# A change to a kernel

A Trainium2 kernel in Tile. Each change is traced through the code before it is run; then its result is given, and at the end why.

## The inputs

From the reference program:

~~~python
kernel_name = 'mk_metaformer_d4_conv_nchw128_50a030'
~~~

The reference program's inputs, by name, type and shape:

~~~text
x: float32 [4, 128, 64, 64]
L0_conv_w_reduce: float32 [32, 128]
L0_conv_b_reduce: float32 [32]
L0_conv_w_span: float32 [392, 32]
L0_conv_b_span: float32 [392]
L0_ffn_W: float32 [128, 128]
L0_ffn_V: float32 [128, 128]
L0_ffn_gamma: float32 [128]
L0_ffn_beta: float32 [128]
L1_conv_w_off: float32 [18, 128, 3, 3]
L1_conv_b_off: float32 [18]
L1_conv_w_mod: float32 [9, 128, 3, 3]
L1_conv_b_mod: float32 [9]
L1_conv_weight: float32 [128, 128, 3, 3]
L1_conv_bias: float32 [128]
L1_ffn_gate_w: float32 [64, 128]
L1_ffn_gate_b: float32 [64]
L1_ffn_weight1: float32 [64, 129, 512]
L1_ffn_weight2: float32 [64, 513, 128]
L2_conv_reweight: float32 [124, 128, 3, 3]
L2_conv_conv_w: float32 [4, 128, 3, 3]
L2_ffn_gate_w: float32 [64, 128]
L2_ffn_gate_b: float32 [64]
L2_ffn_weight1: float32 [64, 129, 512]
L2_ffn_weight2: float32 [64, 513, 128]
L3_conv_w_qkv: float32 [384, 128]
L3_conv_w_out: float32 [128, 128]
L3_conv_b_out: float32 [128]
L3_ffn_router_w: float32 [128, 8]
L3_ffn_router_b: float32 [8]
L3_ffn_expert_w: float32 [8, 128, 128]
L3_ffn_expert_b: float32 [8, 128]
~~~

## The kernel

This version passes the check below. Parts that the changes do not touch are left out, as marked.

~~~python
from contextlib import ExitStack
from functools import partial
import concourse.bass as bass
import concourse.tile as tile
from concourse import mybir
from concourse.masks import make_identity
from concourse._compat import with_exitstack
F32 = mybir.dt.float32
BF16 = mybir.dt.bfloat16
I32 = mybir.dt.int32
U32 = mybir.dt.uint32
AF = mybir.ActivationFunctionType
ALU = mybir.AluOpType
AX = mybir.AxisListType
PSUM = bass.MemoryType.PSUM
ENG = mybir.EngineType
ORDERED = {ENG.PE, ENG.Activation, ENG.DVE, ENG.Pool}
P = 128
B, H, W = 4, 64, 64
N = H * W
CH = 512
NCH = N // CH
ROWS = CH // W
NT = N // P
class Net:
    def __init__(self, tc, ins, out, const, xs):
# ... lines 27 to 29 left out
        self.ident = const.tile([P, P], F32, name="ident")
        make_identity(nc, self.ident)
        self.cent = const.tile([P, P], F32, name="cent")
        nc.vector.tensor_scalar_add(self.cent, self.ident, -1.0 / P)
        self.ewin = const.tile([P, 63], F32, name="ewin")
# ... lines 35 to 37 left out
        for e in (1e-5, 1e-6):
            t = const.tile([P, 1], F32, name=f"eps{len(self.eps)}")
            nc.vector.memset(t, e)
            self.eps[e] = t
    def row_of_ones(self, n, j):
        return self.ident[0:n, j : j + 1].to_broadcast([n, P])
    def chunk(self, b, c):
        return self.xs[:, b, c * CH : (c + 1) * CH]
    def layernorm(self, batches, eps, dst, sb, ps, banks=2, deep=1):
        self.centred(batches, eps, dst, sb, ps, banks, deep)()
    def centred(self, batches, eps, dst, sb, ps, banks=2, deep=1):
# ... lines 49 to 51 left out
        pv = ps.tile([P, CH], F32, name="ln_var", tag="pv", bufs=deep)
        squares = []
        for j, (b, c) in enumerate(todo):
            pd = ps.tile([P, CH], F32, name="ln_d", tag="pd", bufs=banks)
# ... lines 56 to 58 left out
            sq = sb.tile([P, CH], F32, name="ln_sq", tag="ln_sq", bufs=4)
# ... lines 60 to 71 left out
        rstd = sb.tile([P, CH], F32, name="ln_rstd", tag="ln_rstd", bufs=deep)
        nc.scalar.activation(rstd, pv, AF.Sqrt, bias=self.eps[eps])
        nc.vector.reciprocal(rstd, rstd)
        def scaled():
            for j, (b, c) in enumerate(todo):
                rows = slice(32 * (j % 4), 32 * (j % 4) + 32)
                own = 32 * (j % 4) + j // 4
                pb = ps.tile([P, CH], F32, name="ln_r", tag="pd", bufs=banks)
# ... lines 80 to 89 left out
    def normed(self, b, eps, dst, sb, bank):
# ... lines 91 to 93 left out
        def variances(r):
            for q in range(4):
                nc.tensor.matmul(
                    pv[32 * q : 32 * q + 32],
                    self.ewin[:, 31 - r : 63 - r],
                    squares[4 * r + q],
                    start=r == 0,
                    stop=r == 1,
                )
        for c in range(NCH):
# ... lines 104 to 107 left out
            sq = sb.tile([P, CH], F32, name="ln_sq", tag="ln_sq", bufs=6)
# ... lines 109 to 114 left out
        rstd = sb.tile([P, CH], F32, name="ln_rstd", tag="ln_rstd")
# ... lines 116 to 129 left out
def as_shape(t, like):
    return t.rearrange("p (r w) -> p r w", w=W) if len(like.shape) == 3 else t
def padded_pair(net, pool, pad, name):
    side = H + 2 * pad
    out = []
    for i in range(2):
        t = pool.tile([P, side, side], F32, name=f"{name}{i}", bufs=1)
        net.nc.gpsimd.memset(t, 0.0)
        out.append(t)
    return out
def involution(net):
    tc, nc, ins = net.tc, net.nc, net.ins
    K, DIL, PAD, CR = 7, 2, 6, 32
    SIDE = H + 2 * PAD
    TAPS, BLOCKS = 4, 4
    UNITS = 2 * K
    BAND = 16
    SEEN = BAND + 2 * PAD
    SPAN = BAND * W
    EXTRA = DIL * (TAPS - 1)
    with ExitStack() as ctx:
        dram = ctx.enter_context(tc.tile_pool(name="inv_dram", bufs=1, space=bass.MemoryType.DRAM))
        image = dram.tile([B, P, SIDE * SIDE + EXTRA], F32, name="inv_image")
        reds = dram.tile([B, P, N], F32, name="inv_reds")
        held = ctx.enter_context(tc.tile_pool(name="inv_in", bufs=2))
        wspan = held.tile([P, UNITS * BLOCKS * TAPS * 2], F32, name="wspan", bufs=1)
        bias = held.tile([P, UNITS, BLOCKS], F32, name="bspan", bufs=1)
        def load(band):
            b, r = divmod(band, H // BAND)
            seen = held.tile([P, BLOCKS, SEEN * SIDE], F32, name="inv_seen", tag="inv_seen")
            red = held.tile([P, SPAN], F32, name="inv_red", tag="inv_red")
# ... lines 161 to 170 left out
        with tc.tile_pool(name="inv_a", bufs=2) as sb, tc.tile_pool(name="inv_a_ps", bufs=2, space=PSUM) as ps:
            wred = sb.tile([P, TAPS, CR], F32, name="wred", bufs=1)
            bred = sb.tile([P, 1], F32, name="bred", bufs=1)
# ... lines 174 to 176 left out
            zero = sb.tile([P, PAD * SIDE + EXTRA], F32, name="inv_zero", bufs=1)
# ... lines 178 to 181 left out
            rows = [
                [sb.tile([P, ROWS, SIDE], F32, name=f"inv_rows{i}_{c}", bufs=1) for c in range(NCH)]
# ... lines 184 to 195 left out
            def inside(b, c):
                return rows[b % 2][c][:, :, PAD : PAD + W]
            second = net.centred([0], 1e-6, inside, sb, ps, 4, 2)
            for b in range(B):
# ... lines 200 to 202 left out
                for c in range(NCH):
# ... lines 204 to 208 left out
                    pr = ps.tile([P, CH], F32, name="inv_pr", tag="pr")
# ... lines 210 to 216 left out
                    rd = sb.tile([P, CH], F32, name="inv_rd", tag="inv_rd")
# ... lines 218 to 221 left out
        sb = ctx.enter_context(tc.tile_pool(name="inv", bufs=2))
        ps = ctx.enter_context(tc.tile_pool(name="inv_ps", bufs=1, space=PSUM))
        wtap = sb.tile([P, UNITS * BLOCKS * TAPS * 2, 16], F32, name="wtap", bufs=1)
        nc.vector.tensor_copy(wtap, wspan.unsqueeze(2).to_broadcast(list(wtap.shape)))
        wtap = wtap.rearrange("p (u n m) c -> p u n (m c)", u=UNITS, n=BLOCKS)
        fold = sb.tile([P, CR], F32, name="inv_fold", bufs=1)
# ... lines 228 to 230 left out
        def make(unit, seen, red, n):
# ... lines 232 to 234 left out
            for blk in (2 * n, 2 * n + 1):
                pk = ps.tile([P, 2, CH], F32, name="inv_pk", tag="pk", bufs=3)
# ... lines 237 to 248 left out
                prod = sb.tile([P, 2, CH], F32, name="inv_prod", tag="inv_prod", bufs=8)
# ... lines 250 to 264 left out
            return prods
        def add(unit, po, prods, h):
            m = P - CR * (unit % 2)
            for blk, prod in enumerate(prods):
                nc.tensor.matmul(
                    po[CR * blk : CR * (blk + 1), h, :],
                    fold[0:m],
                    prod[0:m, h, :],
                    start=unit == 0,
                    stop=unit == UNITS - 1,
                )
        with tc.manual_schedule(engines=ORDERED):
            before = None
            for band in range(B * H // BAND):
                b, r = divmod(band, H // BAND)
                seen, red = loaded.pop(0)
                po = ps.tile([P, 2, CH], F32, name="inv_out", tag="out")
# ... lines 282 to 296 left out
def recurrence(net):
    tc, nc, ins = net.tc, net.nc, net.ins
    with (
        tc.tile_pool(name="rnn", bufs=1) as sb,
        tc.tile_pool(name="rnn_y", bufs=3) as yp,
        tc.tile_pool(name="rnn_ps", bufs=2, space=PSUM) as ps,
    ):
        w = sb.tile([P, P], F32, name="rnn_w")
        nc.sync.dma_start(w, ins["L0_ffn_W"])
        wt = sb.tile([P, P], F32, name="rnn_wt")
        nc.sync.dma_start(wt, ins["L0_ffn_Wt"])
        vt = sb.tile([P, P], F32, name="rnn_vt")
        nc.sync.dma_start(vt, ins["L0_ffn_Vt"])
        gb = sb.tile([P, 2], F32, name="rnn_gb")
        nc.sync.dma_start(gb[:, 0:1], ins["L0_ffn_gamma"])
        nc.sync.dma_start(gb[:, 1:2], ins["L0_ffn_beta"])
        xn = sb.tile([P, B, N], F32, name="rnn_xn")
        net.layernorm(range(B), 1e-5, lambda b, c: xn[:, b, c * CH : (c + 1) * CH], sb, ps, 3)
        stats = sb.tile([P, B * NCH, nc.vector.BN_STATS_DIM], F32, name="rnn_stats")
        for j in range(B * NCH):
            b, c = divmod(j, NCH)
            pw = ps.tile([P, CH], F32, name="rnn_pw", tag="pd", bufs=3)
            nc.tensor.matmul(pw, wt, xn[:, b, c * CH : (c + 1) * CH], start=True, stop=True)
            nc.vector.bn_stats(stats[:, j, :], pw)
        mv = sb.tile([P, nc.vector.BN_AGGR_DIM], F32, name="rnn_mv")
        nc.vector.bn_aggr(mv, stats.rearrange("p j s -> p (j s)"))
        scale = sb.tile([P, 1], F32, name="rnn_scale")
# ... lines 324 to 326 left out
        shift = sb.tile([P, 1], F32, name="rnn_shift")
# ... lines 328 to 330 left out
        pt = ps.tile([P, CH], F32, name="rnn_pt", tag="pd", bufs=3)
        nc.tensor.transpose(pt[:, 0:P], w, net.ident)
        nc.vector.tensor_copy(wt, pt[:, 0:P])
        LEN, WARM, MOST, BLK = 64, 20, 1.05, 4
        SEGS = N // LEN
        PAIR = B // 2
        pt = ps.tile([P, CH], F32, name="rnn_vv", tag="pd", bufs=3)
        nc.tensor.matmul(pt[:, 0:P], vt, vt, start=True, stop=True)
        norm = sb.tile([P, 1], F32, name="rnn_norm")
        nc.vector.tensor_reduce(norm, pt[:, 0:P], AX.X, ALU.add, apply_absolute_value=True)
        pt = ps.tile([P, CH], F32, name="rnn_nt", tag="pd", bufs=3)
        nc.tensor.transpose(pt[0:1, 0:P], norm, net.ident)
        beyond = sb.tile([1, 2], F32, name="rnn_beyond")
# ... lines 344 to 347 left out
        flag = sb.tile([1, 1], I32, name="rnn_flag")
        nc.vector.tensor_copy(flag, beyond[:, 1:2])
        ends = [sb.tile([P, PAIR, SEGS + 1], F32, name=f"rnn_ends{g}") for g in range(2)]
# ... lines 351 to 353 left out
        sums = net.xs.rearrange("p b (s t) -> p t b s", t=LEN)
        def inputs(t, g):
            py = ps.tile([P, BLK, PAIR, SEGS], F32, name=f"rnn_py{g}", tag=f"py{g}", bufs=2)
            nc.tensor.matmul(
                py, wt, toks[:, t : t + BLK, g * PAIR : (g + 1) * PAIR, :], start=True, stop=True
            )
            return py
        def sweep(first, add, starts):
            last = list(starts)
            py = [inputs(first, g) for g in range(2)]
            for t0 in range(first, LEN, BLK):
                ys = [
                    yp.tile([P, BLK, PAIR, SEGS], F32, name=f"rnn_y{g}", tag=f"y{g}") for g in range(2)
# ... lines 367 to 384 left out
        def begin():
            return [e[:, :, 0:SEGS] for e in ends]
# ... lines 387 to 393 left out
def deformable(net):
    tc, nc, ins = net.tc, net.nc, net.ins
    KK, PAD = 9, 1
    SIDE = H + 2
    NO = 3 * KK
    Q4 = 4
    with ExitStack() as ctx:
        dram = ctx.enter_context(tc.tile_pool(name="dcn_dram", bufs=1, space=bass.MemoryType.DRAM))
        tables = [dram.tile([SIDE, SIDE, 4, P], F32, name=f"dcn_table{b}") for b in range(B)]
        one = ctx.enter_context(tc.tile_pool(name="dcn", bufs=1))
        sb = ctx.enter_context(tc.tile_pool(name="dcn_s", bufs=2))
        ps = ctx.enter_context(tc.tile_pool(name="dcn_ps", bufs=2, space=PSUM))
        woff = one.tile([P, KK, 32], F32, name="dcn_woff")
# ... lines 407 to 409 left out
        boff = one.tile([P, 1], F32, name="dcn_boff")
# ... lines 411 to 414 left out
        wk = one.tile([P, KK, P], F32, name="dcn_wk")
        nc.sync.dma_start(wk, ins["L1_conv_weight"])
        bias = one.tile([P, 1], F32, name="dcn_bias")
        nc.sync.dma_start(bias, ins["L1_conv_bias"])
        zero = one.tile([SIDE, P], F32, name="dcn_zero")
        nc.vector.memset(zero, 0.0)
        grids = []
        for axis in range(2):
            grid = one.tile([P, NT, KK], I32, name=f"dcn_grid{axis}")
# ... lines 424 to 430 left out
            t = one.tile([P, NT, KK], F32, name=f"dcn_at{axis}")
# ... lines 432 to 434 left out
        def new(name, dtype=F32):
            kept = 2 if name == "idx" or name[0] == "w" else 1
            return sb.tile([P, NT, KK], dtype, name=f"dcn_{name}", tag=f"dcn_{name}", bufs=kept)
        made = {}
        def plan(b):
            xp = pads[b % 2]
            tag = "pd" if b else "pt"
            def bank(tag=tag):
                return ps.tile([P, CH], F32, name=f"dcn_{tag}", tag=tag, bufs={"pt": 3, "pv": 1}.get(tag, 2))
            def inside(c):
                return xp[:, PAD + c * ROWS : PAD + (c + 1) * ROWS, PAD : PAD + W]
# ... lines 446 to 452 left out
            for c2 in range(NCH // 2):
                xt = sb.tile([W, 2 * ROWS, P], F32, name="dcn_xt", tag="dcn_xt")
# ... lines 455 to 468 left out
            off = sb.tile([P, NT, NO], F32, name="dcn_off", tag="dcn_off")
            for c4 in range(NCH // Q4):
# ... lines 471 to 484 left out
                om = sb.tile([P, CH], F32, name="dcn_om", tag="dcn_om")
# ... lines 486 to 496 left out
        def places(b, off):
# ... lines 498 to 534 left out
            made[b] = (tables[b].rearrange("y x q c -> (y x) (q c)"), idx, wq)
        def finish(b, c, po):
            xo = net.chunk(b, c)
            nc.vector.scalar_tensor_tensor(out=xo, in0=po, scalar=bias, in1=xo, op0=ALU.add, op1=ALU.add)
# ... lines 539 to 541 left out
        for b in range(B):
# ... lines 543 to 546 left out
            for c in range(NCH):
                po = ps.tile([P, CH], F32, name="dcn_out", tag="out")
                for k in range(KK):
                    pt = ps.tile([P, CH], F32, name="dcn_pt", tag="pt", bufs=3)
                    for i in range(4):
                        j = 4 * c + i
                        g = sb.tile([P, 4 * P], F32, name="dcn_g", tag="g", bufs=12)
# ... lines 554 to 559 left out
                        s = sb.tile([P, P], F32, name="dcn_part", tag="part", bufs=8)
# ... lines 561 to 573 left out
                    st = sb.tile([P, CH], F32, name="dcn_st", tag="st")
# ... lines 575 to 577 left out
def expert_choice(net, layer):
    tc, nc, ins = net.tc, net.nc, net.ins
    E, D, HID = 64, P, 512
    NH = HID // P
    EG = 4
    GROUPS = E // EG
    CG = P // EG
    PAIRS = B // 2
    EARLY, LATE = 3, 2
    GONE = -3.0e38
    w1, w2 = ins[f"L{layer}_ffn_weight1"], ins[f"L{layer}_ffn_weight2"]
    with ExitStack() as ctx:
        keep = ctx.enter_context(tc.tile_pool(name="moe", bufs=1))
        early = ctx.enter_context(tc.tile_pool(name="moe_w", bufs=EARLY))
        gate = keep.tile([D, E], F32, name="moe_gate")
        nc.sync.dma_start(gate, ins[f"L{layer}_ffn_gate_w"])
        gbias = keep.tile([P, 1], F32, name="moe_gbias")
        b2 = keep.tile([P, D], F32, name="moe_b2")
# ... lines 596 to 598 left out
        b1 = keep.tile([E, HID], F32, name="moe_b1")
        nc.sync.dma_start(b1, w1[:, D, :])
        b1t = keep.tile([P, NH, E], F32, name="moe_b1t")
        pooled = keep.tile([P, E, CG], F32, name="moe_pooled")
        nc.gpsimd.memset(pooled, 0.0)
        acts = [keep.tile([P, NH, EG, CG], F32, name=f"moe_act{i}") for i in range(2)]
        for t in acts:
            nc.gpsimd.memset(t, 0.0)
        FROM = E - EG
        back = keep.tile([P, PAIRS, FROM + P], F32, name="moe_back")
# ... lines 609 to 612 left out
        chosen = [keep.tile([P, N], F32, name=f"moe_chosen{i}") for i in range(PAIRS)]
        totals = [keep.tile([P, 1], F32, name=f"moe_total{i}") for i in range(PAIRS)]
        cgate = keep.tile([D, E], F32, name="moe_cgate")
        def load(g):
            wp = early if g % (EARLY + LATE) < EARLY else late
            e0 = g * EG
            t1 = wp.tile([D, EG, HID], F32, name="moe_w1", tag="w1")
            nc.sync.dma_start(t1, w1[e0 : e0 + EG, 0:D, :].rearrange("e d h -> d e h"))
            t2 = wp.tile([P, EG, NH * D], F32, name="moe_w2", tag="w2")
            nc.sync.dma_start(t2, w2[e0 : e0 + EG, 0:HID, :].rearrange("e (p i) o -> p e (i o)", i=NH))
            return t1, t2
        weights = [load(g) for g in range(EARLY)]
        with (
            tc.tile_pool(name="moe_a", bufs=2) as sb,
            tc.tile_pool(name="moe_a_ps", bufs=3, space=PSUM) as ps,
            tc.manual_schedule(engines=ORDERED),
        ):
            def bank(tag, name):
                return ps.tile([P, CH], F32, name=f"moe_{name}", tag=tag, bufs=3 if tag in "ab" else 1)
            stats = {}
            def stat(p, j):
                if j == 0:
                    stats[p] = (bank("pv", "pv"), [])
                pv, squares = stats[p]
                pd = bank("a", "pd")
                nc.tensor.matmul(pd, net.cent, net.chunk(2 * p + j // NCH, j % NCH), start=True, stop=True)
                sq = sb.tile([P, CH], F32, name="moe_sq", tag="moe_sq", bufs=6)
                nc.scalar.activation(sq, pd, AF.Square)
                squares.append(sq)
                if j % 4 == 1 and j > 4:
                    variances(p, j // 4 - 1)
            def variances(p, r):
                pv, squares = stats[p]
                for q in range(4):
                    nc.tensor.matmul(
                        pv[32 * q : 32 * q + 32],
                        net.ewin[:, 31 - r : 63 - r],
                        squares[4 * r + q],
                        start=r == 0,
                        stop=r == 3,
                    )
            rstds, turned = {}, {}
            def scales(p):
                variances(p, 3)
                rstd = sb.tile([P, CH], F32, name="moe_rstd", tag="moe_rstd")
                nc.scalar.activation(rstd, stats[p][0], AF.Sqrt, bias=net.eps[1e-5])
                rstds[p] = rstd
            def inverted(p):
                nc.vector.reciprocal(rstds[p], rstds[p])
            def turn_scales(p):
                pt = bank("a", "pr")
                for k in range(4):
                    nc.tensor.transpose(pt[:, k * P : (k + 1) * P], rstds[p][:, k * P : (k + 1) * P], net.ident)
                turned[p] = sb.tile([P, 2, NCH, 4], F32, name="moe_turned", tag="moe_turned")
                nc.vector.tensor_copy(
                    turned[p].rearrange("p i (a q) k -> p k q (i a)", q=4),
                    pt.rearrange("p (k q r) -> p k q r", q=4, r=32)[:, :, :, 0:4],
                )
# ... lines 671 to 692 left out
            def largest(p):
                top = sb.tile([P, 8], F32, name="moe_top", tag="moe_top")
                nc.vector.max(out=top, in_=chosen[p])
                neg = sb.tile([P, 1], F32, name="moe_neg", tag="moe_neg")
                nc.vector.tensor_scalar_mul(neg, top[:, 0:1], -1.0)
                tops[p] = (top, neg)
            def exponentials(p):
                exps[p] = sb.tile([P, N], F32, name="moe_exp", tag="moe_exp", bufs=1)
                nc.scalar.activation(exps[p], chosen[p], AF.Exp, bias=tops[p][1], accum_out=totals[p])
            def choose(p):
                lg = chosen[p]
                nc.vector.match_replace(out=lg, in_to_replace=tops[p][0], in_values=lg, imm_value=GONE)
                nc.vector.reciprocal(totals[p], totals[p])
                nc.vector.scalar_tensor_tensor(
                    out=lg, in0=lg, scalar=GONE, in1=exps[p], op0=ALU.is_equal, op1=ALU.mult
                )
                diags[p] = sb.tile([P, P], F32, name="moe_diag", tag="moe_diag")
                nc.vector.tensor_scalar_mul(diags[p], net.ident, totals[p])
            accs = {}
            def pool(p, t, on_scalar):
                if t == 0:
                    accs[p] = bank("acc", "acc")[:, 0 : 2 * E]
                pt = bank("b", "pt")[:, 0 : 3 * P].rearrange("p (n c) -> p n c", c=P)
                tok = slice(t * P, (t + 1) * P)
                for i in range(2):
                    nc.tensor.transpose(pt[:, 1 + i, :], net.xs[:, 2 * p + i, tok], net.ident)
                nc.tensor.matmul(pt[:, 0, :], chosen[p][:, tok], diags[p], start=True, stop=True)
                tt = sb.tile([P, 3, P], F32, name="moe_tt", tag="moe_tt", bufs=3)
                scale = turned[p][:, :, t // 4, t % 4]
                nc.scalar.copy(tt[:, 1:3, :], pt[:, 1:3, :])
                if on_scalar:
                    for i in range(2):
                        half = slice(i * E, (i + 1) * E)
                        nc.scalar.activation(tt[:, 0, half], pt[:, 0, half], AF.Copy, scale=scale[:, i : i + 1])
                else:
                    nc.vector.tensor_mul(
                        tt[:, 0, :].rearrange("p (i e) -> p i e", e=E),
                        pt[:, 0, :].rearrange("p (i e) -> p i e", e=E),
                        scale.unsqueeze(2).to_broadcast([P, 2, E]),
                    )
                return tt
            def gather(p, t, tt):
                for i in range(2):
                    half = slice(i * E, (i + 1) * E)
                    nc.tensor.matmul(
                        accs[p][:, half],
                        tt[:, 1 + i, :],
                        tt[:, 0, half],
                        start=t == 0 and i == 0,
                        stop=t == NT - 1 and i == 1,
                    )
            def centre(p):
                raw = sb.tile([P, 2 * E], F32, name="moe_raw", tag="moe_raw")
                nc.scalar.copy(raw, accs[p])
                pc = bank("a", "pc")[:, 0 : 2 * E]
                nc.tensor.matmul(pc, net.cent, raw, start=True, stop=True)
                nc.vector.tensor_copy(
                    pooled[:, :, 2 * p : 2 * p + 2], pc.rearrange("p (i e) -> p e i", e=E)
                )
# ... lines 752 to 757 left out
            for i in range(NH):
                nc.tensor.transpose(pg[:, i, 0:E], b1[:, i:HID:NH], net.ident[0:E, 0:E])
            nc.vector.tensor_copy(b1t, pg[:, :, 0:E])
            for j in range(2, 2 * NCH):
# ... lines 762 to 779 left out
            for n in range(PAIRS * NT):
                p, t = divmod(n, NT)
                tt = pool(p, t, p == 0 and t > 10)
                if before:
                    gather(*before)
# ... lines 785 to 798 left out
        ob = ctx.enter_context(tc.tile_pool(name="moe_out", bufs=1))
        ots = [ob.tile([P, D], F32, name=f"moe_ot{i}") for i in range(PAIRS)]
        with (
            tc.tile_pool(name="moe_b", bufs=2) as sb,
            tc.tile_pool(name="moe_b_ps", bufs=2, space=PSUM) as ps,
            tc.tile_pool(name="moe_w_b", bufs=LATE) as late,
            tc.manual_schedule(engines=ORDERED),
        ):
            def first(g):
                e0 = g * EG
                t1, t2 = weights.pop(0) if weights else load(g)
                ph = ps.tile([P, HID], F32, name="moe_ph", tag="ph")
                for j in range(EG):
                    nc.tensor.matmul(
                        ph[j * CG : (j + 1) * CG], pooled[:, e0 + j, :], t1[:, j, :], start=True, stop=True
                    )
                hs = sb.tile([P, HID], F32, name="moe_hs", tag="hs")
                nc.scalar.copy(hs, ph)
                return hs, t2
            def turn(g, hs):
                e0 = g * EG
                pt = ps.tile([P, NH, EG, CG], F32, name="moe_pt2", tag="pt2")
                for i in range(NH):
                    nc.tensor.transpose(pt[:, i].rearrange("p j k -> p (j k)"), hs[:, i:HID:NH], net.ident)
                hid = sb.tile([P, NH, EG, B], F32, name="moe_hid", tag="hid")
                nc.vector.tensor_add(
                    hid,
                    pt[:, :, :, 0:B],
                    b1t[:, :, e0 : e0 + EG].unsqueeze(3).to_broadcast([P, NH, EG, B]),
                )
                act = acts[g % 2]
                nc.scalar.activation(act[:, :, :, 0:B], hid, AF.Gelu)
                return act
            def second(g, act, t2):
                po = ps.tile([P, D], F32, name="moe_po", tag="po")
                for i in range(NH):
                    for j in range(EG):
                        nc.tensor.matmul(
                            po[j * CG : (j + 1) * CG],
                            act[:, i, j, :],
                            t2[:, j, i * D : (i + 1) * D],
# ... lines 840 to 842 left out
                out = sb.tile([P, D], F32, name="moe_outs", tag="outs", bufs=3)
                nc.vector.tensor_copy(out, po)
                return out
            handed = ps.tile([P, PAIRS, D], F32, name="moe_handed", tag="handed", bufs=1)
            def hand(g, out):
                for p in range(PAIRS):
                    nc.tensor.matmul(
                        handed[:, p, :],
                        back[:, p, FROM - EG * g : FROM - EG * g + P],
                        out,
                        start=g == 0 and p == 0,
                        stop=g == GROUPS - 1 and p == PAIRS - 1,
                    )
            hs, t2, act, outs = {}, {}, {}, {}
# ... lines 857 to 868 left out
        with tc.tile_pool(name="moe_c_ps", bufs=8, space=PSUM) as ps:
            for p in range(PAIRS):
                for c in range(NCH):
                    for i in range(2):
                        py = ps.tile([P, CH], F32, name="moe_py", tag="py")
                        part = slice(i * E, (i + 1) * E)
                        nc.tensor.matmul(
                            py, ots[p][part], chosen[p][part, c * CH : (c + 1) * CH], start=True, stop=True
                        )
                        xo = net.chunk(2 * p + i, c)
                        nc.vector.tensor_add(xo, xo, py)
def convolution(net):
    tc, nc, ins = net.tc, net.nc, net.ins
    KK, PAD, CLIPPED = 9, 1, 124
    with tc.tile_pool(name="conv", bufs=2) as sb, tc.tile_pool(name="conv_ps", bufs=2, space=PSUM) as ps:
        wk = sb.tile([P, KK, P], F32, name="conv_w", bufs=1)
        nc.sync.dma_start(wk[:, :, 0:CLIPPED], ins["L2_conv_reweight"])
        nc.sync.dma_start(wk[:, :, CLIPPED:P], ins["L2_conv_conv_w"])
        nc.vector.tensor_scalar(
            wk[:, :, 0:CLIPPED], wk[:, :, 0:CLIPPED], -1.0, 1.0, op0=ALU.max, op1=ALU.min
        )
        pads = padded_pair(net, sb, PAD, "conv_pad")
        for b in range(B):
            xp = pads[b % 2]
            def inside(_, c):
                return xp[:, PAD + c * ROWS : PAD + (c + 1) * ROWS, PAD : PAD + W]
            net.layernorm([b], 1e-6, inside, sb, ps, 4)
            whole = xp[:, PAD : PAD + H, PAD : PAD + W]
            nc.vector.tensor_scalar(whole, whole, -1.0, 1.0, op0=ALU.max, op1=ALU.min)
            for c in range(NCH):
                po = ps.tile([P, CH], F32, name="conv_po", tag="po")
                for k in range(KK):
                    i, j = divmod(k, 3)
                    seen = xp[:, c * ROWS + i : c * ROWS + i + ROWS, j : j + W]
                    nc.tensor.matmul(as_shape(po, seen), wk[:, k, :], seen, start=k == 0, stop=k == KK - 1)
                xo = net.chunk(b, c)
                nc.vector.tensor_add(xo, xo, po)
def attention(net):
    tc, nc, ins = net.tc, net.nc, net.ins
    HEADS, DH = 4, 32
    SCALE = DH ** (-0.5)
    QT = CH // P
    NG = B * NCH
    LEAD = 6
    with ExitStack() as ctx:
        dram = ctx.enter_context(tc.tile_pool(name="att_dram", bufs=1, space=bass.MemoryType.DRAM))
        waiting = [dram.tile([P, N], F32, name=f"att_waiting{b}") for b in range(B)]
        one = ctx.enter_context(tc.tile_pool(name="att", bufs=1))
        wo = one.tile([P, P], F32, name="att_wo")
        nc.sync.dma_start(wo, ins["L3_conv_w_out"])
        bo = one.tile([P, 1], F32, name="att_bo")
        nc.sync.dma_start(bo, ins["L3_conv_b_out"])
        ones_b = one.tile([P, P], BF16, name="att_ones_b")
        nc.vector.memset(ones_b, 1.0)
        ones_f = one.tile([P, DH], F32, name="att_ones_f")
        nc.vector.memset(ones_f, 1.0)
        ident_b = one.tile([P, P], BF16, name="att_ident_b")
        nc.vector.tensor_copy(ident_b, net.ident)
        parts = one.tile([P, QT, P], BF16, name="att_parts")
        nc.vector.memset(parts, 0.0)
        cw = one.tile([P, 3 * P], F32, name="att_cw")
        with tc.tile_pool(name="att_w", bufs=1) as wp, tc.tile_pool(name="att_w_ps", bufs=1, space=PSUM) as ps:
            wqkv = wp.tile([P, 3 * P], F32, name="att_wqkv")
            nc.sync.dma_start(wqkv, ins["L3_conv_w_qkv"])
            pw = ps.tile([P, CH], F32, name="att_pw")
            nc.tensor.matmul(pw[:, 0 : 3 * P], net.cent, wqkv, start=True, stop=True)
            nc.vector.tensor_copy(cw, pw[:, 0 : 3 * P])
        sb = ctx.enter_context(tc.tile_pool(name="att_s", bufs=2))
        ps = ctx.enter_context(tc.tile_pool(name="att_ps", bufs=1, space=PSUM))
        def bank(tag, dtype=F32):
            return ps.tile([P, CH], dtype, name=f"att_{tag}", tag=tag, bufs={"sc": 3}.get(tag, 1))
        def banks():
            return ps.tile([P, 2, CH], F32, name="att_mx", tag="mx", bufs=2)
        def new_query():
            return sb.tile([P, CH], F32, name="att_q", tag="att_q", bufs=3)
        def pair():
            return sb.tile([P, 2, CH], F32, name="att_pair", tag="att_pair", bufs=1)
        state = {}
        def project(b):
            ks = sb.tile([P, N], F32, name="att_k", tag="att_k")
            scale = sb.tile([P, CH], F32, name="att_scale", tag="att_scale", bufs=1)
            turned = sb.tile([P, NCH, QT], F32, name="att_turned", tag="att_turned")
            qs = {}
            state[b] = (ks, qs, turned)
            for c in range(0, NCH, 2):
                pd = banks()
                for i in range(2):
                    nc.tensor.matmul(pd[:, i, :], net.cent, net.chunk(b, c + i), start=True, stop=True)
                sq = pair()
                nc.scalar.activation(sq, pd, AF.Square)
                yield
                pv = banks()[:, 0, :]
                r = c // 4
                for i in range(2):
# ... lines 963 to 965 left out
                    )
                rows = slice(32 * (c % 4), 32 * (c % 4) + 64)
                if r == 0:
                    nc.vector.tensor_copy(scale[rows], pv[rows])
                else:
                    nc.vector.tensor_add(scale[rows], scale[rows], pv[rows])
                yield
            nc.scalar.activation(scale, scale, AF.Sqrt, bias=net.eps[1e-6])
            for i in range(QT):
                part = scale[:, i * P : (i + 1) * P]
                nc.vector.reciprocal(part, part)
                yield
            for c in range(0, NCH, 2):
                pb = banks()
                for i in range(2):
                    rows = slice(32 * ((c + i) % 4), 32 * ((c + i) % 4) + 32)
                    own = rows.start + c // 4
                    nc.tensor.matmul(
                        pb[:, i, :],
                        net.ident[rows, own : own + 1].to_broadcast([32, P]),
                        scale[rows],
                        start=True,
                        stop=True,
                    )
                for i in range(2):
                    pk = bank("sc")
                    nc.tensor.matmul(pk, cw[:, P : 2 * P], net.chunk(b, c + i), start=True, stop=True)
                    k = ks[:, (c + i) * CH : (c + i + 1) * CH]
                    nc.scalar.copy(k, pk)
                    nc.vector.tensor_mul(k, k, pb[:, i, :])
                q = None if b == 0 and c == 0 else pair()
                for i in range(2):
                    pq = bank("sc")
                    nc.tensor.matmul(pq, cw[:, 0:P], net.chunk(b, c + i), start=True, stop=True)
                    if q is None:
                        qs[c + i] = new_query()
                    into = qs[c + i] if q is None else q[:, i, :]
                    nc.scalar.activation(into, pq, AF.Copy, scale=SCALE)
                    nc.vector.tensor_mul(into, into, pb[:, i, :])
                if q is not None:
                    nc.sync.dma_start(waiting[b][:, c * CH : (c + 2) * CH].rearrange("p (i t) -> p i t", i=2), q)
                yield
            pt = banks()[:, 0, :]
            for k in range(QT):
                nc.tensor.transpose(pt[:, k * P : (k + 1) * P], scale[:, k * P : (k + 1) * P], net.ident)
            nc.vector.tensor_copy(
                turned.rearrange("p (r q) k -> p k q r", q=4),
# ... lines 1013 to 1015 left out
        def query(b, c):
            q = new_query()
            nc.sync.dma_start(q, waiting[b][:, c * CH : (c + 1) * CH])
            state[b][1][c] = q
        vals = {}
        def values(b, c):
            if c == 0:
                vals[b] = one.tile([P, NT, P], F32, name="att_vals", tag="att_vals")
            pv = bank("sc").rearrange("p (t c) -> p t c", c=P)
            for t in range(QT):
                tok = slice((QT * c + t) * P, (QT * c + t + 1) * P)
                nc.tensor.matmul(pv[:, t, :], net.xs[:, b, tok], cw[:, 2 * P : 3 * P], start=True, stop=True)
            nc.vector.tensor_mul(
                vals[b][:, QT * c : QT * (c + 1), :],
                pv,
                state[b][2][:, c, :].unsqueeze(2).to_broadcast([P, QT, P]),
            )
        lows = {}
        def pass_a(g):
            b, c = divmod(g, NCH)
            ks, qs, _ = state[b]
            q = qs[c]
            low = sb.tile([P, QT, HEADS], F32, name="att_low", tag="att_low")
            for t in range(QT):
                most = sb.tile([P, HEADS, NCH], F32, name="att_most", tag="att_most")
                for kc in range(NCH):
                    for half in range(2):
                        pm = banks()
                        for i in range(2):
                            h = 2 * half + i
                            r = slice(h * DH, (h + 1) * DH)
                            nc.tensor.matmul(
                                pm[:, i, :],
                                q[r, t * P : (t + 1) * P],
                                ks[r, kc * CH : (kc + 1) * CH],
                                start=True,
                                stop=True,
                            )
                        nc.vector.tensor_reduce(most[:, 2 * half : 2 * half + 2, kc], pm, AX.X, ALU.max)
                        if kc == NCH - 1 and half == 1:
                            nc.vector.tensor_reduce(low[:, t, :], most, AX.X, ALU.max, negate=True)
                            if t == QT - 1:
                                finish_a(low, pm[:, 0, 0 : QT * HEADS])
                        yield
        def finish_a(low, left):
            part = parts.rearrange("p t (h j) -> p t h j", h=HEADS)
            left = left.rearrange("p (t h) -> p t h", h=HEADS)
            nc.vector.tensor_copy(left, low)
            for j in range(3):
                nc.vector.tensor_copy(part[:, :, :, j], left)
                if j < 2:
                    nc.vector.tensor_sub(left, left, part[:, :, :, j])
        def bring(g):
            pt = bank("sc", BF16)
            for t in range(QT):
                nc.tensor.transpose(pt[:, t * P : (t + 1) * P], parts[:, t, :], ident_b)
            rows = sb.tile([P, CH], BF16, name="att_rows", tag="att_rows")
            nc.vector.tensor_copy(rows, pt)
            lows[g] = rows
        def lowered(g, h):
            r = slice(h * DH, (h + 1) * DH)
            pe = bank("sc")
            nc.tensor.matmul(pe, ones_b[r], lows[g][r], start=True, stop=False)
            return pe
        def product(block, b, t, ex, half):
            if t == 0 and half == 0:
                block["pv"] = bank("pv")
            cols = slice(half * CH // 2, (half + 1) * CH // 2)
            for h in range(HEADS):
                r = slice(h * DH, (h + 1) * DH)
                nc.tensor.matmul(
                    block["pv"][r, cols],
                    vals[b][:, t, r],
                    ex[:, h, cols],
                    start=t == 0 and half == 0,
                    stop=t == NT - 1 and half == 1,
                )
        def add_up(block, t, ex):
            name = "sum" if t % 3 == 1 else "acc"
            if t < 2:
                block[name] = sb.tile([P, HEADS, CH], F32, name=f"att_{name}", tag=f"att_{name}", bufs=2)
                if t == 1:
                    nc.sync.dma_start(block["sum"], ex)
                else:
                    nc.gpsimd.tensor_copy(block["acc"], ex)
            elif t % 3 == 1:
                nc.gpsimd.dma_start(block["sum"], ex, accum_op=ALU.add)
            else:
                nc.gpsimd.tensor_add(block["acc"], block["acc"], ex)
        def join(block):
            nc.gpsimd.dma_start(block["sum"], block["acc"], accum_op=ALU.add)
        def take(block):
            block["hidden"] = sb.tile([P, CH], F32, name="att_hidden", tag="att_hidden", bufs=1)
            nc.scalar.copy(block["hidden"], block["pv"])
        def total(block):
            po = bank("sc")
            for h in range(HEADS):
                nc.tensor.matmul(
                    po[h * DH : (h + 1) * DH], ones_f, block["sum"][:, h, :], start=True, stop=True
                )
            block["inv"] = sb.tile([P, CH], F32, name="att_inv", tag="att_inv", bufs=1)
            nc.vector.tensor_copy(block["inv"], po)
        def invert(block, i):
            part = block["inv"][:, i * P : (i + 1) * P]
            nc.vector.reciprocal(part, part)
        def scale(block):
            nc.gpsimd.tensor_mul(block["hidden"], block["hidden"], block["inv"])
        def project_out(block, g):
            po = bank("sc")
            nc.tensor.matmul(po, wo, block["hidden"], start=True, stop=True)
            xo = net.chunk(*divmod(g, NCH))
            nc.vector.scalar_tensor_tensor(out=xo, in0=po, scalar=bo, in1=xo, op0=ALU.add, op1=ALU.add)
        with tc.manual_schedule(engines=ORDERED):
            for _ in project(0):
# ... lines 1130 to 1140 left out
            def at(slot, do, *args):
                queue.setdefault(slot, []).append(partial(do, *args))
            first = lowered(0, 2)
            before = None
            for g in range(NG):
                b, c = divmod(g, NCH)
                ks, qs, _ = state[b]
                if c == 6 and b + 1 < B:
                    side = project(b + 1)
                block = {}
                for t in range(NT):
                    slot = g * NT + t
                    ex = sb.tile([P, HEADS, CH], F32, name="att_ex", tag="att_ex", bufs=5)
                    for half in range(2):
                        next(a, None)
                        heads = (2, 3) if half == 0 else (0, 1)
                        scores = (first, lowered(g, heads[1]))
                        for h, pe in zip(heads, scores):
                            r = slice(h * DH, (h + 1) * DH)
                            nc.tensor.matmul(pe, ks[r, t * P : (t + 1) * P], qs[c][r], start=False, stop=True)
                            nc.scalar.activation(ex[:, h, :], pe, AF.Exp)
                        if half == 0:
                            first = lowered(g, 0)
                        elif slot + 1 < NG * NT:
                            first = lowered(g + (t == NT - 1), 2)
                        if before:
                            product(*before, half)
                    if before:
                        of, _, ot, oe = before
# ... lines 1170 to 1172 left out
                    for do in queue.pop(slot, ()):
                        do()
                    if c == 0 and b and t % 4 == 0:
                        values(b, t // 4)
                    if t == 20 and g + 2 < NG:
                        query(*divmod(g + 2, NCH))
                    if t == NT - LEAD - 1:
# ... lines 1180 to 1182 left out
                        if ahead < NG:
# ... lines 1184 to 1186 left out
                            a = pass_a(ahead)
                    if t == NT - 3 and g + 1 < NG:
                        bring(g + 1)
                    next(side, None)
# ... lines 1191 to 1196 left out
                at(slot + 16, project_out, block, g)
            for half in range(2):
                product(*before, half)
            take(block)
            add_up(block, t, ex)
# ... lines 1202 to 1204 left out
def top2_experts(net):
    tc, nc, ins = net.tc, net.nc, net.ins
    E, Q4 = 8, 4
    QUADS = B * NCH // Q4
    with ExitStack() as ctx:
        one = ctx.enter_context(tc.tile_pool(name="top2", bufs=1))
        sb = ctx.enter_context(tc.tile_pool(name="top2_s", bufs=2))
        ps = ctx.enter_context(tc.tile_pool(name="top2_ps", bufs=2, space=PSUM))
        wr = one.tile([P, 32], F32, name="top2_wr")
        nc.sync.dma_start(wr, ins["L3_ffn_router_w"])
        br = one.tile([P, 1, E], F32, name="top2_br")
        nc.sync.dma_start(br[:, 0, :], ins["L3_ffn_router_b"].to_broadcast([P, E]))
        be = one.tile([P, Q4, P], F32, name="top2_be")
        nc.sync.dma_start(be, ins["L3_ffn_expert_b"].rearrange("r (q c) -> r q c", c=P))
        we = one.tile([P, E, P], F32, name="top2_we")
        nc.sync.dma_start(we, ins["L3_ffn_expert_w"].rearrange("e d c -> d e c"))
        number = one.tile([P, 16, E], I32, name="top2_number")
        nc.gpsimd.iota(number, pattern=[[0, 16], [1, E]], base=-E, channel_multiplier=0)
        rank = one.tile([P, 16, E], F32, name="top2_rank")
        nc.vector.tensor_scalar_mul(rank, number, -1.0)
        gates = []
        for i in range(2):
            t = one.tile([P, Q4, P], F32, name=f"top2_gates{i}")
            nc.vector.memset(t, 0.0)
            gates.append(t)
        def bank(tag):
            return ps.tile([P, CH], F32, name=f"top2_{tag}", tag=tag, bufs={"pw": 4}.get(tag, 2))
        def small(name, last=1):
            shape = [P, 16, last] if last > 1 else [P, 16]
            return sb.tile(shape, F32, name=f"top2_{name}", tag=f"top2_{name}")
        def of_token(t):
            return t.unsqueeze(2).to_broadcast([P, 16, E])
        def first_best(lg, name):
            most = small(f"most{name}")
            nc.vector.tensor_reduce(most, lg, AX.X, ALU.max)
            hit = small(f"hit{name}", E)
            nc.vector.tensor_tensor(hit, lg, of_token(most), ALU.is_equal)
            nc.vector.tensor_mul(hit, hit, rank)
            place = small(f"place{name}")
            nc.vector.tensor_reduce(place, hit, AX.X, ALU.max)
            nc.vector.tensor_tensor(hit, rank, of_token(place), ALU.is_equal)
            return most, hit
        def choose(pt, g):
            v = pt.rearrange("p (k q c) -> p k q c", k=Q4, q=Q4)
            rstd = sb.tile([P, Q4, Q4], F32, name="top2_rstd", tag="top2_rstd")
# ... lines 1250 to 1252 left out
            lg4 = lg.rearrange("p (k q) e -> p k q e", q=Q4)
            nc.vector.tensor_mul(lg4, v[:, :, :, 0:E], rstd.unsqueeze(3).to_broadcast([P, Q4, Q4, E]))
            nc.vector.tensor_add(lg, lg, br.to_broadcast([P, 16, E]))
            most0, hit0 = first_best(lg, 0)
            rest = small("rest", E)
            nc.vector.scalar_tensor_tensor(
                out=rest, in0=hit0, scalar=-3e38, in1=lg, op0=ALU.mult, op1=ALU.add
            )
            most1, hit1 = first_best(rest, 1)
# ... lines 1262 to 1272 left out
            for i in range(2):
                nc.vector.tensor_mul(
                    dst[:, 0, i], src[:, i], rstd.unsqueeze(3).to_broadcast([P, Q4, Q4, 4])
                )
                nc.vector.tensor_copy(dst[:, 1, i], src[:, i])
        made = {}
        def prepare(quad):
            b, r = divmod(quad, NCH // Q4)
            d = sb.tile([P, Q4, CH], F32, name="top2_d", tag="top2_d")
            squares = []
            for q in range(Q4):
# ... lines 1284 to 1286 left out
                sq = sb.tile([P, CH], F32, name="top2_sq", tag="top2_sq", bufs=4)
                nc.scalar.activation(sq, pd, AF.Square)
                squares.append(sq)
                if q % 2:
                    yield
            pl = bank("pd")
            rows = [slice(32 * q, 32 * q + 32) for q in range(Q4)]
            for q in range(Q4):
                nc.tensor.matmul(pl[rows[q]], wr, d[:, q, :], start=True, stop=False)
            for q in range(Q4):
                nc.tensor.matmul(pl[rows[q]], net.ewin[:, 31 - E : 63 - E], squares[q], start=False, stop=True)
            lt = sb.tile([P, CH], F32, name="top2_lt", tag="top2_lt")
            nc.scalar.copy(lt, pl)
            yield
            pt = bank("pd")
            for k in range(Q4):
                tok = slice(k * P, (k + 1) * P)
                nc.tensor.transpose(pt[:, tok], lt[:, tok], net.ident)
            g = gates[quad % 2]
            choose(pt, g)
# ... lines 1307 to 1309 left out
            for k in range(Q4):
                nc.tensor.transpose(pg[:, k * P : (k + 1) * P], g[:, k, :], net.ident)
            gt = sb.tile([P, CH], F32, name="top2_gt", tag="top2_gt")
            nc.scalar.copy(gt, pg)
            made[quad] = (d, gt)
            yield
        def gated(quad, q, i):
            d, gt = made[quad]
            out = []
            for j in range(4):
                rows = slice(32 * j, 32 * j + 32)
                own = 32 * j + 2 * q + i
                pw = bank("pw")
                nc.tensor.matmul(
                    pw, net.ident[rows, own : own + 1].to_broadcast([32, P]), gt[rows], start=True, stop=True
                )
                out.append(pw)
            for j in range(4):
                xg = sb.tile([P, CH], F32, name="top2_xg", tag="top2_xg", bufs=9)
# ... lines 1329 to 1332 left out
        with tc.manual_schedule(engines=ORDERED):
# ... lines 1334 to 1337 left out
            for n, (quad, q, i) in enumerate(halves):
                if q == 0 and i == 0 and quad + 1 < QUADS:
                    side = prepare(quad + 1)
                now, ready = ready, gated(*halves[n + 1]) if n + 1 < len(halves) else None
                if i == 0:
                    po = bank("po")
                    nc.tensor.matmul(po, be[:, q, :], made[quad][1], start=True, stop=False)
                for j in range(4):
                    nc.tensor.matmul(po, we[:, 4 * i + j, :], now[j], start=False, stop=i == 1 and j == 3)
                next(side, None)
                if i == 1:
                    b, c = divmod(quad * Q4 + q, NCH)
                    xo = net.chunk(b, c)
                    nc.vector.tensor_add(xo, xo, po)
                    nc.sync.dma_start(net.out[b, :, c * CH : (c + 1) * CH], xo)
PHASES = (
# ... lines 1354 to 1363 left out
def metaformer(ctx, tc, ins, out):
    nc = tc.nc
    const = ctx.enter_context(tc.tile_pool(name="const", bufs=1))
    xs = const.tile([P, B, N], F32, name="xs")
    for b in range(B):
        nc.sync.dma_start(xs[:, b, :], ins["x"][b])
    net = Net(tc, ins, out, const, xs)
    for phase in PHASES:
        phase(net)
# ... lines 1373 to 1375 left out
    def column(v):
        return v.reshape(-1, 1)
    def taps(v):
        return v.reshape(v.shape[0], v.shape[1], 9).transpose(1, 2, 0)
# ... lines 1380 to 1409 left out
def kernel(**inputs):
# ... lines 1411 to 1414 left out
    for name, v in laid_out(inputs).items():
        arrays[f"in_{name}"] = v
        ins[name] = nc.dram_tensor(
            f"in_{name}", v.shape, mybir.dt.from_np(v.dtype), kind="ExternalInput"
        ).ap()
    out = nc.dram_tensor("out", (B, P, N), F32, kind="ExternalOutput").ap()
# ... lines 1421 to 1425 left out
~~~

## The check

Each version is built for the chip and then run in the instruction-level simulator with its race detector on. The run must end, and the outputs must be finite and agree with the reference within bounds. A version can fail by a data race, a semaphore race, a deadlock, NaN or inf, wrong values, a read of memory that it has not written, or a refusal by the build. The simulator fills memory that was never written with NaN and refuses most reads of bytes that still belong to an earlier tile. Tile gives a tile its slot at its first write; tiles of one tag take their slots in the order in which the code first writes them, while other ready work may be reordered; a deadlock over slots is found when the kernel is built.

## Change 1, to the kernel above

~~~diff
--- before.py
+++ after.py
@@ -918,8 +918,6 @@
         nc.sync.dma_start(wo, ins["L3_conv_w_out"])
         bo = one.tile([P, 1], F32, name="att_bo")
         nc.sync.dma_start(bo, ins["L3_conv_b_out"])
-        ones_b = one.tile([P, P], BF16, name="att_ones_b")
-        nc.vector.memset(ones_b, 1.0)
         ones_f = one.tile([P, DH], F32, name="att_ones_f")
         nc.vector.memset(ones_f, 1.0)
         ident_b = one.tile([P, P], BF16, name="att_ident_b")
@@ -928,6 +926,15 @@
         nc.vector.memset(parts, 0.0)
         cw = one.tile([P, 3 * P], F32, name="att_cw")
         with tc.tile_pool(name="att_w", bufs=1) as wp, tc.tile_pool(name="att_w_ps", bufs=1, space=PSUM) as ps:
+            ones_b = []
+            for i in range(2):
+                three = wp.tile([P, 1], F32, name=f"att_three{i}")
+                nc.vector.tensor_reduce(
+                    three, net.ident.rearrange("p (h j) -> p h j", j=32)[:, :, 3 * i : 3 * i + 3], AX.XY, ALU.add
+                )
+                t = one.tile([P, P], BF16, name=f"att_ones_b{i}")
+                nc.vector.tensor_copy(t, three.to_broadcast([P, P]))
+                ones_b.append(t)
             wqkv = wp.tile([P, 3 * P], F32, name="att_wqkv")
             nc.sync.dma_start(wqkv, ins["L3_conv_w_qkv"])
             pw = ps.tile([P, CH], F32, name="att_pw")
@@ -1040,18 +1047,23 @@
                 most = sb.tile([P, HEADS, NCH], F32, name="att_most", tag="att_most")
                 for kc in range(NCH):
                     for half in range(2):
-                        pm = banks()
+                        alone = g == 0 and half == 0
+                        pm = [bank("sc") for i in range(2)] if alone else banks()
                         for i in range(2):
                             h = 2 * half + i
                             r = slice(h * DH, (h + 1) * DH)
                             nc.tensor.matmul(
-                                pm[:, i, :],
+                                pm[i] if alone else pm[:, i, :],
                                 q[r, t * P : (t + 1) * P],
                                 ks[r, kc * CH : (kc + 1) * CH],
                                 start=True,
                                 stop=True,
                             )
-                        nc.vector.tensor_reduce(most[:, 2 * half : 2 * half + 2, kc], pm, AX.X, ALU.max)
+                        if alone:
+                            for h in range(2):
+                                nc.vector.tensor_reduce(most[:, h, kc : kc + 1], pm[h], AX.X, ALU.max)
+                        else:
+                            nc.vector.tensor_reduce(most[:, 2 * half : 2 * half + 2, kc], pm, AX.X, ALU.max)
                         if kc == NCH - 1 and half == 1:
                             nc.vector.tensor_reduce(low[:, t, :], most, AX.X, ALU.max, negate=True)
                             if t == QT - 1:
@@ -1065,6 +1077,7 @@
                 nc.vector.tensor_copy(part[:, :, :, j], left)
                 if j < 2:
                     nc.vector.tensor_sub(left, left, part[:, :, :, j])
+            nc.vector.tensor_copy(part[:, :, 1::2, 3:6], part[:, :, 0::2, 0:3])
         def bring(g):
             pt = bank("sc", BF16)
             for t in range(QT):
@@ -1073,9 +1086,11 @@
             nc.vector.tensor_copy(rows, pt)
             lows[g] = rows
         def lowered(g, h):
-            r = slice(h * DH, (h + 1) * DH)
             pe = bank("sc")
-            nc.tensor.matmul(pe, ones_b[r], lows[g][r], start=True, stop=False)
+            for i in range(2 if h % 2 == 0 else 1):
+                r = slice((h + i) * DH, (h + i + 1) * DH)
+                cols = slice(i * CH // 2, CH // 2 * (i + 1)) if h % 2 == 0 else slice(0, CH)
+                nc.tensor.matmul(pe[:, cols], ones_b[i][r], lows[g][r, cols], start=i == 0, stop=False)
             return pe
         def product(block, b, t, ex, half):
             if t == 0 and half == 0:
@@ -1122,7 +1137,9 @@
             nc.gpsimd.tensor_mul(block["hidden"], block["hidden"], block["inv"])
         def project_out(block, g):
             po = bank("sc")
-            nc.tensor.matmul(po, wo, block["hidden"], start=True, stop=True)
+            for h in range(HEADS):
+                r = slice(h * DH, (h + 1) * DH)
+                nc.tensor.matmul(po[r], wo[:, r], block["hidden"], start=True, stop=True)
             xo = net.chunk(*divmod(g, NCH))
             nc.vector.scalar_tensor_tensor(out=xo, in0=po, scalar=bo, in1=xo, op0=ALU.add, op1=ALU.add)
         with tc.manual_schedule(engines=ORDERED):
~~~

### Trace

1. The diff, hunk by hunk.
- Hunk 1 removes the all-ones `ones_b` and its memset.
- Hunk 2 builds two masks `ones_b[0..1]`, BF16 [128,128] in pool `one`, from `three` [128,1] in `wp`, a VectorE reduce over a view of `net.ident`.
- Hunk 3: in `pass_a`, for `g == 0 and half == 0`, the two score matmuls go to two tiles of tag "sc" (bufs 3) instead of one "mx" tile, with one reduce each.
- Hunk 4 adds a VectorE copy inside `parts` at the end of `finish_a`.
- Hunk 5: `lowered` for even h issues two matmuls into column halves of one "sc" tile `pe`, from two different row slices.
- Hunk 6 splits the `project_out` matmul into four by output partitions of one "sc" tile.

2. Hunk 2, values. The view is `ident` as [p, 4, 32], sliced `3*i : 3*i+3`, summed over both free axes. `three[p]` is 1 when p mod 32 lies in {0,1,2} for i=0, in {3,4,5} for i=1, else 0. Partition 33 gives 1 and 0; partition 36 gives 0 and 1. Both values are exact in BF16. `ident` is written by `make_identity` in `__init__`, and `t` is written whole by `tensor_copy` before any `lowered`. Growth is 256 bytes per partition.

3. Hunk 4. `part` is [p, t=4, h=4, j=32]. The loop writes j=0,1,2 for all heads; the rest holds the zeros of `nc.vector.memset(parts, 0.0)`. The new copy writes heads 1,3 at j=3..5 from heads 0,2 at j=0..2. In each t block of 128 elements the source is 0..2 and 64..66, the destination 35..37 and 99..101: disjoint. Every tile's source was written by the copies just before it on VectorE, and Tile tracks that read-after-write on `parts`. The next `finish_a` rewrites the same places; `bring` reads `parts` through tracked transposes.

4. Hunk 5, values. After `bring`, `rows` partition h*32+j holds part j of head h for query token t*128+p in column t*128+p.
- h=2, i=0: r=64:96, cols 0:256, mask 0 selects rows 64..66, head 2's three parts. Correct.
- h=2, i=1: r=96:128, cols 256:512, mask 1 selects rows 99..101, the copy of head 2's parts. Correct.
- h=3: one matmul, r=96:128, cols 0:512, mask 0 selects rows 96..98 only, so the copied rows 99..101 are multiplied by zero. Correct.
- h=0 and h=1 are the same with rows 0:32 and 32:64.

5. Hunk 5, written-bits. Does `start=i == 0` leave the second half accumulating onto old data? The Trainium skill, "PSUM — Partial Sum Buffer", states that a first matmul clears the bits of the whole bank over the quadrants it writes, and that a later one without the flag overwrites where the bit is clear. The i=0 output has 128 partitions, so all four quadrants are cleared; i=1 overwrites cols 256:512 and sets their bits. The score matmul `nc.tensor.matmul(pe, ks[r, ...], qs[c][r], start=False, stop=True)` then adds over all 512 columns. The sums are right if the writes are ordered.

6. Hunk 5, bank access. `pe` is [128, 512] F32, 2048 bytes per partition: one bank. The Trainium skill, "TensorE: Matmul & The Clock Gate", states that the row of the tile position is the start partition of `lhsT` and `rhs`, and that matmuls in distinct row groups run concurrently, starting a few nanoseconds apart. In `first = lowered(0, 2)` the i=0 matmul has operands at partition 64 and the i=1 matmul at partition 96, each with K=32: row tiles 64 and 96. Both write all four quadrants of the same bank, back to back.

7. Does anything separate the two? They write disjoint columns, `pe[:, 0:256]` and `pe[:, 256:512]`, and both inputs were written long before: the masks at set-up, `lows[g]` by one `tensor_copy(rows, pt)`. Tile gives two TensorE instructions on one tile queue order only, which does not cover different row tiles. `manual_schedule(engines=ORDERED)` fixes issue order, not completion before the next start. No wait stands between the two lines of the loop. The Trainium skill, "PSUM — Partial Sum Buffer", states that different row tiles may not access one bank at the same time, that software must synchronise them, and that disjoint columns of a bank and quadrant still collide. This is a PSUM bank conflict, present at each even-head call: `lowered(0, 2)`, then `lowered(g, 0)` at half 0 (rows 0 and 32) and `lowered(..., 2)` at half 1, for every slot from 0 to 1023.

8. The later write into the same bank. For h=2 the score matmul uses row tile 64, while the i=1 matmul used row tile 96; between them stand `product` matmuls or `lowered(g, 3)`, but again only queue order. Before the change both writers of `pe` used the same `r`, hence one row tile. This is a second instance of the fault of step 7.

9. Hunk 3. For g=0, t=0, kc=0, half=0: h=0 (row tile 0) writes `pm[0]`, h=1 (row tile 32) writes `pm[1]`. They are two live tiles, so two banks; no shared bank between row tiles. Each is read by its own reduce into `most[:, h, kc:kc+1]`, shape [128,1] from [128,512]; heads 2,3 come from the "mx" path at half 1. Both tiles are released before the `yield`, so 2 of 3 "sc" slots suffice when no third and fourth tile is held. `finish_a(low, pm[:, 0, 0:16])` runs only at half 1, where `alone` is false and `pm` is an "mx" tile. In the main loop `pass_a(ahead)` could meet a held `first`, which makes 3 of 3 at most. The lines that drive `pass_a(0)` and set `ahead` are left out. PSUM stays at sc 3 + mx 4 + pv 1 = 8 banks.

10. Hunk 6. Each matmul has K=128 with operands at partition 0, so one row position; outputs `po[0:32]` to `po[96:128]` are four column tiles, which may share a bank on disjoint partitions. `wo[:, r]` is [128,32], giving output channels r, the same product as before. Each `start=True` clears only its own quadrant and nothing accumulates. The `scalar_tensor_tensor` reads `po` after all four, tracked by Tile.

11. Weighing. Hunks 2, 3, 4 and 6 close on their own lines; shapes, space and values hold throughout, and no slot cycle shows in the printed code. Hunk 5 puts two unsynchronised writes from row tiles 64 and 96 into one bank, first at `first = lowered(0, 2)` and then on every trip, on every schedule since the pair is adjacent in issue order. The forecast is a data race reported as a PSUM bank conflict; a refusal of the same pair at build time is the lesser alternative.

Verdict before the run: it fails with a data race (chance of passing: 12 in 100).

### Result

The version failed with a data race.

~~~text
PsumBankConflict: PSUM bank conflict (core 0): PE WRITE(att_sc_27870) and the earlier PE WRITE(att_sc_27870) both use PSUM bank 5, partitions 0-31, and nothing orders them: the earlier instruction is PE instruction #8608 and engine PE is only synchronized with PE instructions through #8602. PSUM collision: two Tensor Engine matmuls from different row tiles (stationary operands at SBUF partitions 64 and 96, tiling mode 32x128) write the same PSUM bank quadrant (partitions 0-127 and 0-127) without ordering. The PE array runs different row tiles of one tiling mode concurrently; on trn2 this is NRT error 1004 (PSUM_COLLISION) at 4 or more fp32 columns per matmul and silently wrong sums at 1-2 columns.
Prior Instruction I-27871 :  PE Matmult out=[dt.float32@att_sc_27870_set:[[512, 128], [1, 256]]] in=[dt.bfloat16@att_rows_27818_set+32768:[[512, 32], [1, 256]], dt.bfloat16@att_ones_b0_27273_set+8192:[[128, 32], [1, 128]]] start_tensor_calc=True stop_tensor_calc=False tile_size=(32, 128) tile_position=(64, 0) ldweights=False 
Current Instruction I-27872 :  PE Matmult out=[dt.float32@att_sc_27870_set+256:[[512, 128], [1, 256]]] in=[dt.bfloat16@att_rows_27818_set+49408:[[512, 32], [1, 256]], dt.bfloat16@att_ones_b1_27277_set+12288:[[128, 32], [1, 128]]] start_tensor_calc=False stop_tensor_calc=False tile_size=(32, 128) tile_position=(96, 0) ldweights=False 
~~~

## Trying a fix

Step 7 found this fault: `att_sc_27870` is its `pe`, bank 5 its bank, and I-27871 and I-27872 its two matmuls at partitions 64 and 96. Step 8's later write needs the same cure, so both halves must stay in head h's row tile.

~~~diff
--- before.py
+++ after.py
@@ -1078,5 +1078,5 @@
                 if j < 2:
                     nc.vector.tensor_sub(left, left, part[:, :, :, j])
-            nc.vector.tensor_copy(part[:, :, 1::2, 3:6], part[:, :, 0::2, 0:3])
+            nc.vector.tensor_copy(part[:, :, 0::2, 3:6], part[:, :, 0::2, 0:3])
         def bring(g):
             pt = bank("sc", BF16)
@@ -1089,5 +1089,5 @@
             pe = bank("sc")
             for i in range(2 if h % 2 == 0 else 1):
-                r = slice((h + i) * DH, (h + i + 1) * DH)
+                r = slice(h * DH, (h + 1) * DH)
                 cols = slice(i * CH // 2, CH // 2 * (i + 1)) if h % 2 == 0 else slice(0, CH)
                 nc.tensor.matmul(pe[:, cols], ones_b[i][r], lows[g][r, cols], start=i == 0, stop=False)
~~~

Every writer of one `pe` now has one row tile, so queue order suffices. For head 2, mask 0 picks rows 64 to 66 and mask 1 their copies at 67 to 69; head 0 likewise. The copy's source and destination stay disjoint, and odd heads keep mask 0. Tiles and slots are unchanged. The remaining risk is a second fault after this early stop, in the split output projection or a left-out line; it weighs little. Chance of passing: 90 in 100.

The patched version passed the check.

The run confirms the patch: race-free, it ended with outputs within bounds; it was not run on a chip. The patch cures the fault, since both halves and the score matmul take head h's row tile. It gives up the halves' separate row tiles and the copies in the odd heads' rows. Mask 1 and its copy are now redundant: mask 0 would serve both halves. No run tested another hunk alone.

## Why change 1 failed

The deciding rule is the one that step 7 takes from the PSUM page: different row tiles may not use one bank at once, disjoint columns included, and software must synchronise them. Before the change `lowered` and the score matmul both used head h's `r`, so queue order was enough.

A chip would be harmed: that page reports error 1004 at 4 or more fp32 columns per matmul, and these write 256.

The trace in hindsight. Steps 6 and 7 decided it: row tiles 64 and 96, one bank, no wait. Step 7's 1024 slots (32 × 32) hold for `lowered(g, 0)`, but its "every slot from 0 to 1023" is one too many for `lowered(..., 2)` at half 1: `elif slot + 1 < NG * NT` skips slot 1023. Step 9's "could meet a held `first`, which makes 3 of 3 at most" is wrong too. `alone` needs `g == 0`, and `first = lowered(0, 2)` reads `lows[0]`, which `bring` makes from what `pass_a(0)` leaves in `parts`. The score tiles of tag "sc" are therefore all taken before any `first` is held, and a later `pass_a` takes none. The lines that drive `pass_a(0)` are left out, so this rests on the values that `lowered(0, 2)` needs.

The second instance in step 8 was not reached in the failing run; in the patched version the score matmul and both halves share `r`. Hunks 3 and 6 stand unchanged in the patched version, which passed, so nothing in steps 9 and 10 was a fault that the check finds, though neither hunk ran alone. The written-bits of step 5 are borne out by outputs within bounds. The copy of step 3 and the cross-head reads of step 4 were changed by the patch, so their values as first written never ran to an output. The doubt about a build refusal is settled: the build accepted the pair.

To carry over. When a change adds a matmul with K below 128 into a PSUM bank that another matmul also writes, compare the start partitions of their SBUF operands. Different row tiles of one tiling mode that write one bank and quadrant can collide even on disjoint columns, and queue order does not separate them. Give them one row tile, separate banks, or a wait for the first to complete.
